# A change to a kernel

A Trainium2 kernel in raw Bass. Each change is traced through the code before it is run; then its result is given, and at the end why.

## The inputs

From the reference program:

~~~python
kernel_name = 'mk_xattn_ffn_d1_seqx_r4_db1f3e'
~~~

The reference program's inputs, by name, type and shape:

~~~text
x: float32 [32, 112, 512]
ctx_2048: float32 [32, 375, 512]
L0_xattn_q_w: float32 [512, 512]
L0_xattn_q_b: float32 [512]
L0_xattn_k_w: float32 [512, 512]
L0_xattn_k_b: float32 [512]
L0_xattn_v_w: float32 [512, 512]
L0_xattn_v_b: float32 [512]
L0_xattn_k_img_w: float32 [512, 512]
L0_xattn_k_img_b: float32 [512]
L0_xattn_v_img_w: float32 [512, 512]
L0_xattn_v_img_b: float32 [512]
L0_xattn_o_w: float32 [512, 512]
L0_xattn_o_b: float32 [512]
L0_xattn_norm_q_w: float32 [512]
L0_xattn_norm_k_w: float32 [512]
L0_xattn_norm_k_img_w: float32 [512]
L0_ffn_w_router: float32 [512]
L0_ffn_wq: float32 [512, 2048]
L0_ffn_bq: float32 [2048]
L0_ffn_wk: float32 [512, 1024]
L0_ffn_bk: float32 [1024]
L0_ffn_wv: float32 [512, 1024]
L0_ffn_bv: float32 [1024]
L0_ffn_wo: float32 [2048, 512]
L0_ffn_w_gate: float32 [512, 2048]
L0_ffn_w_up: float32 [512, 2048]
L0_ffn_w_down: float32 [2048, 512]
L0_ffn_ln1_w: float32 [512]
L0_ffn_ln2_w: float32 [512]
~~~

## The kernel

This version passes the check below. Parts that the changes do not touch are left out, as marked.

~~~python
from contextlib import ExitStack
import concourse.bass as bass
from concourse import mybir
ACT = mybir.ActivationFunctionType
ALU = mybir.AluOpType
AX = mybir.AxisListType
F32 = mybir.dt.float32
F32R = mybir.dt.float32r
BF16 = mybir.dt.bfloat16
B, L, D = 32, 112, 512
IMG, CTX = 257, 375
TXT = CTX - IMG
NH, HD = 16, 32
P = 128
KC = D // P
GH = P // HD
# ... lines 17 to 20 left out
CHUNK_C = TXT + 1
CTXC = TXT + IMG_MAIN
TOK_ROWS = (L, TXT, P, P)
KEY_AT = (None, 0, TAIL + 1, TAIL + 1 + P)
# ... lines 25 to 27 left out
CTX_PARTS = (slice(0, TXT), slice(TXT, CTXC))
CHUNKS = [(0, CHUNK_C), (CHUNK_C, P), (CHUNK_C + P, P)]
TOPK = max(1, int(L * 0.125))
S = B * TOPK
NC = S // L
BPC = B // NC
FH, FKV, FD = 16, 8, 128
FF = 2048
# ... lines 36 to 38 left out
LAG = 3
WARM = 16
MASKED = -1e30
FAR = 1000.0
# ... lines 43 to 48 stand in the diff
VALUE_TILES = [(half, c) for half in range(2) for c in range(EARLY)] + [(half, EARLY) for half in range(2)]
def build(nc, t, out):
    with ExitStack() as ctx:
        def sb(name, shape, dt=F32):
            return ctx.enter_context(nc.sbuf_tensor(name, shape, dt))
        def sem(name):
            return ctx.enter_context(nc.semaphore(name))
        ps = ctx.enter_context(nc.psum_tensor("ps", [P, 8, 512], F32))
        bank0, bank1 = ps[:, 0, :], ps[:, 1, :]
# ... lines 58 to 60 left out
        ident = sb("ident", [P, P])
# ... lines 62 to 67 left out
        later = sb("later", [L, L], BF16)
        slot_far = sb("slot_far", [L, TOPK])
        token_no = sb("token_no", [L, 1])
        token_base = sb("token_base", [L, NC])
        tok = sb("tok", [L, NC], mybir.dt.int32)
# ... lines 73 to 80 left out
        def p1(name, shape, dt=F32):
            return phase1.enter_context(nc.sbuf_tensor(name, shape, dt))
# ... lines 83 to 95 left out
        ctx_raw = p1("ctx_raw", [P, KC, CTXC])
        ctx_hi = p1("ctx_hi", [P, KC, CTXC], F32R)
        ctx_lo = p1("ctx_lo", [P, KC, CTXC], F32R)
# ... lines 99 to 103 left out
        normed_last = under_qT.enter_context(nc.sbuf_tensor("normed_last", [L, D], F32))
# ... lines 105 to 112 left out
        def qp(name, shape, dt=F32):
            return q_phase.enter_context(nc.sbuf_tensor(name, shape, dt))
# ... lines 115 to 125 left out
        v_txt = p1("v_txt", [CHUNK_C, D])
# ... lines 127 to 134 left out
        xh = p1("xh", [L, 2, D])
# ... lines 136 to 142 left out
        v_tail = xh[0:B, 0]
# ... lines 144 to 146 left out
        ones_last = p1("ones_last", [CHUNK_C, HD])
        ones_all = p1("ones_all", [P, HD])
        top = [p1(f"top{e}", [L, P]) for e in range(2)]
        topT = [p1(f"topT{e}", [P, L], F32R) for e in range(2)]
        prob_img = p1("prob_img", [P, 2, GH * L])
        nq_row = prob_img[:].rearrange("p a n -> p (a n)")[:, 0:D]
        prob = p1("prob", [P, 2, 3, GH * L])
        prob_flat = prob[:].rearrange("p a c n -> p (a c n)")
# ... lines 155 to 158 left out
        equal = p1("equal", [L, L])[:]
        chosen = p1("chosen", [L, B], BF16)
# ... lines 161 to 166 stand in the diff
        raw_weights.close()
        over_v_img = ExitStack()
        over_v_img.enter_context(nc.sbuf_tensor("ring_front", [P, 6 * FF], F32))
        x_last = over_v_img.enter_context(nc.sbuf_tensor("x_last", [L, D], F32))
        over_v_img.close()
# ... lines 172 to 193 left out
        hT_lo = over_normed.enter_context(nc.sbuf_tensor("hT_lo", [P, KC, S], F32R))
# ... lines 195 to 215 left out
        mlp.enter_context(nc.sbuf_tensor("mlp_gap", [P, FH * S - 10 * S - 4 * D], F32))
        gate_up_hi = mlp.enter_context(nc.sbuf_tensor("gate_up_hi", [P, 3, 2, KC, P], F32R))
# ... lines 218 to 221 left out
        mid_sq = over_vals.enter_context(nc.sbuf_tensor("mid_sq", [P, KC, S], F32))
        over_vals.close()
# ... lines 224 to 228 left out
        neg_top = sb("neg_top", [L, NC])
        prob_sum = sb("prob_sum", [L, NC])
# ... lines 231 to 236 stand in the diff
        over_cos_k.close()
        cos_k = sb("cos_k", [P, S])
# ... lines 239 to 242 left out
        consts_zeroed, consts_ready = sem("consts_zeroed"), sem("consts_ready")
# ... lines 244 to 247 left out
        pro_full, pro_done, vtail_stored = sem("pro_full"), sem("pro_done"), sem("vtail_stored")
        ctx_loaded, ctx_hi_done, ctx_lo_done = sem("ctx_loaded"), sem("ctx_hi_done"), sem("ctx_lo_done")
# ... lines 250 to 256 left out
        b0_full, b0_done, b1_full, b1_done = sem("b0_full"), sem("b0_done"), sem("b1_full"), sem("b1_done")
        mean_full, xT_lo_done = sem("mean_full"), sem("xT_lo_done")
        sq_done, rms_inv = sem("sq_done"), sem("rms_inv")
        scaled, turned, kq_done = sem("scaled"), sem("turned"), sem("kq_done")
        tail_step, tail_scaled, tail_turned = sem("tail_step"), sem("tail_scaled"), sem("tail_turned")
        tail_ready = sem("tail_ready")
        norms_loaded, out_rows_loaded = sem("norms_loaded"), sem("out_rows_loaded")
# ... lines 264 to 266 left out
        top_full, topT_ready, pick_loaded, pick_ready = sem("top_full"), sem("topT_ready"), sem("pick_loaded"), sem("pick_ready")
        st_full, exp_done, img_summed, tail_added = sem("st_full"), sem("exp_done"), sem("img_summed"), sem("tail_added")
        pv_full, norm_step, pv_done = sem("pv_full"), sem("norm_step"), sem("pv_done")
        oT_hi_done, oT_lo_done, xres_loaded, xres_ready = sem("oT_hi_done"), sem("oT_lo_done"), sem("xres_loaded"), sem("xres_ready")
# ... lines 271 to 273 left out
        xh_stored, out_stored, score_turned = sem("xh_stored"), sem("out_stored"), sem("score_turned")
# ... lines 275 to 277 left out
        rank_step, rank_done, chosen_ready, before_full, hot_ready = sem("rank_step"), sem("rank_done"), sem("chosen_ready"), sem("before_full"), sem("hot_ready")
        tok_full, tok_ready, rope_full, rope_ready = sem("tok_full"), sem("tok_ready"), sem("rope_full"), sem("rope_ready")
# ... lines 280 to 297 left out
        down_hi_done, down_lo_done, down_step = sem("down_hi_done"), sem("down_lo_done"), sem("down_step")
        m_hi_done, m_lo_done = sem("m_hi_done"), sem("m_lo_done")
# ... lines 300 to 323 stand in the diff
            return w[:, :, cols], lo[:, :, cols], head_hi[:, t_ % 4]
        def rotated_half(t_):
            return rows4[:, t_ % 4] if t_ < NHEAD - AMONG else rotated[:, t_ % 2]
        @block.sync
        def _(sp):
# ... lines 329 to 346 left out
            def load_tail(n):
                sp.dma_start(v_last[TXT:TXT + 1, :], vtail_dram[bass.ds(n, 1)]).then_inc(vtail_loaded, 16)
            def store(p):
                sp.wait_ge(h_ready, p + 1)
                sp.dma_start(xh_dram.rearrange("(b l) d -> b l d", b=B)[bass.ds(p, 1)].rearrange("o l d -> l (o d)"),
                             xh[:].rearrange("l a d -> l (a d)")).then_inc(xh_stored, 16)
                sp.wait_ge(out_ready, p + 1)
                sp.dma_start(out[bass.ds(p, 1)].rearrange("o l d -> l (o d)"), out_sb[:]).then_inc(out_stored, 16)
            def pre():
# ... lines 356 to 400 left out
                sp.wait_ge(ctx_lo_done, 2)
# ... lines 402 to 404 left out
                sp.wait_ge(pro_done, 2)
                sp.dma_start(vtail_dram, v_tail).then_inc(vtail_stored, 16)
# ... lines 407 to 426 stand in the diff
                sp.dma_start(bv_row[:], t["bv"].partition_broadcast(L)).then_inc(fvec_loaded, 16)
                for c in range(EARLY):
                    sp.wait_ge(gathered[c], 16)
                sp.dma_start(wk, t["wk"].rearrange("(c p) n -> p c n", p=P)).then_inc(ring_loaded[1], 16)
                store(p)
            over_batches(sp, pre, body, last)
            store(B - 1)
            sp.wait_ge(xh_stored, 16 * B)
# ... lines 435 to 446 left out
            for e in range(4):
# ... lines 448 to 450 left out
                else:
                    sp.wait_ge(mid_full, KC)
# ... lines 453 to 462 stand in the diff
                nc.gpsimd.tensor_tensor(tile_var[:, col], tile_mv[:, t_, 1:2], ln_eps[:], ALU.add).then_inc(ln1_fixed, 1)
                pool.wait_ge(ln1_fixed, 2 * t_ + 1)
# ... lines 465 to 468 left out
            def normalise_h(p):
# ... lines 470 to 475 left out
                nc.gpsimd.tensor_scalar(ln2_shift[:], ln2_mv[:, 0:1], ln2_rstd[:], -1.0, ALU.mult, ALU.mult).then_inc(ln2_fixed, 1)
                pool.wait_ge(ln2_fixed, 3 * p + 3)
                pool.sem_inc(passed, 1)
                nc.gpsimd.tensor_scalar(xh[:, 1], xh[:, 0], ln2_rstd[:], ln2_shift[:], ALU.mult, ALU.add).then_inc(h_ready, 1)
            def inverse_rms(n, k):
                pool.wait_ge(sq_done, 3 * n + k)
                nc.gpsimd.tensor_tensor(rstd1[:, k:k + 1], sq_sum[:, k:k + 1], neg_half[:], ALU.pow).then_inc(rms_inv, 1)
            def sum_image(i, g):
# ... lines 484 to 490 stand in the diff
            def residual(i):
                pool.wait_ge(xres_loaded, 16 * i + 16)
                nc.gpsimd.tensor_tensor(xh[:, 0], xh[:, 0], out_bias[:], ALU.add).then_inc(xres_ready, 1)
            def pre():
                nc.gpsimd.memset(ident[:], 0.0)
                nc.gpsimd.memset(later[:], 1.0).then_inc(consts_zeroed, 1)
                pool.wait_ge(consts_zeroed, 1)
                nc.gpsimd.affine_select(out=ident[:], in_=ident[:], compare_op=ALU.not_equal, fill=1.0, base=0,
# ... lines 499 to 539 left out
                nc.gpsimd.tensor_tensor(rstd1[0:B, 4:5], sq_sum[0:B, 4:5], rms_eps[0:B], ALU.add).then_inc(tail_step, 1)
# ... lines 541 to 544 left out
                pool.wait_ge(qp_full, NT)
                nc.gpsimd.memset(k_hi[:, :, NKEY - 1:NKEY].bitcast(F32), 0.0)
# ... lines 547 to 569 stand in the diff
            def token_roots(cols, turn):
                pool.wait_ge(sums_ready, cols.stop)
                nc.gpsimd.tensor_scalar(sums[:, cols], sums[:, cols], 1.0 / D, RMS_EPS, ALU.mult, ALU.add).then_inc(root_ready, 1)
                pool.wait_ge(root_ready, turn)
                nc.gpsimd.tensor_tensor(rstd[:, cols], sums[:, cols], neg_half[0:L].to_broadcast([L, cols.stop - cols.start]), ALU.pow).then_inc(rstd_ready, 1)
            def value_weights_lo(half, part):
# ... lines 576 to 591 stand in the diff
                pool.wait_ge(xres_loaded, 16 * i + 16)
                nc.gpsimd.tensor_tensor(x_last[:], x_last[:], out_bias[:], ALU.add).then_inc(xres_ready, 1)
# ... lines 594 to 596 left out
            over_batches(pool, pre, body, last)
# ... lines 598 to 655 left out
        def _(act):
            def split_ctx(n, part):
                cols = CTX_PARTS[part]
                if part == 0:
                    act.wait_ge(ctx_loaded, 16 * n + 16)
                nc.scalar.activation(ctx_hi[:, :, cols], ctx_raw[:, :, cols], ACT.Copy).then_inc(ctx_hi_done, 1)
# ... lines 662 to 679 left out
            def squares(n, k):
                rows = TOK_ROWS[k]
                _, done, _, slot = key_slot(n, k)
# ... lines 683 to 689 left out
            def split_kq(n):
                act.wait_ge(q_loaded, 16 * n + 16)
                nc.scalar.activation(q_hi[:], q_all[:], ACT.Copy)
                for k in range(1, 4):
                    rows = TOK_ROWS[k]
                    cols = slice(KEY_AT[k], KEY_AT[k] + rows)
                    k_turned = ps[:, 2 + k, 0:KC * rows].rearrange("p (c l) -> p c l", c=KC)
                    act.wait_ge(turned, 3 * n + k)
                    nc.scalar.activation(k_hi[:, :, cols], k_turned, ACT.Copy)
                    last = nc.scalar.activation(k_all[:, :, cols], k_turned, ACT.Copy)
# ... lines 700 to 713 stand in the diff
                dst = (v_a, v_b)[k]
                act.wait_ge(full, slot + 1)
                if not isinstance(n, int) or n:
# ... lines 717 to 724 stand in the diff
            def pre():
                def query_piece(c):
                    act.wait_ge(centred, c + 1)
                    nc.scalar.activation(w_hi["q"][:, c, :], stage[:, c // 2, D * (c % 2):D * (c % 2) + D], ACT.Copy).then_inc(piece_hi, 1)
# ... lines 729 to 737 left out
                for k in range(NT + 1):
# ... lines 739 to 757 left out
                    if k in (22, 24):
                        split_ctx(0, k // 2 - 11)
# ... lines 760 to 763 left out
                act.wait_ge(pro_done, 1)
                act.wait_ge(sq_done, 3)
# ... lines 766 to 792 stand in the diff
            def value_weights_hi(half):
                act.wait_ge(ring_loaded[0], 16)
                cols = slice(512 * half, 512 * half + 512)
                nc.scalar.activation(wv_hi[:, :, cols], wv[:, :, cols], ACT.Copy).then_inc(w_hi_done, 1)
            def token_squares(c):
                act.wait_ge(gathered[c], 16)
                if c:
                    act.wait_ge(sums_ready, c)
                nc.scalar.activation(tok_junk[:], xh_sel[:, c, 1], ACT.Square, accum_out=sums[:, c:c + 1]).then_inc(sums_ready, 1)
            def token_normed(c):
                nc.scalar.activation(normed[:, c], xh_sel[:, c, 1], ACT.Copy, scale=rstd[:, c:c + 1]).then_inc(normed_ready, 1)
            def hT_early(kc):
# ... lines 805 to 821 stand in the diff
                o_hi_part(i, 0)
                act.wait_ge(rstd_ready, 1)
                token_normed(0)
                exps(i, 3)
# ... lines 826 to 835 left out
            def weights_hi(t_):
# ... lines 837 to 841 left out
                w, _, hi = head_weights(t_)
# ... lines 843 to 940 left out
        def _(dve):
# ... lines 942 to 957 left out
            def add_bias(n, k):
                rows, bias = TOK_ROWS[k], (None, k_bias, ki_bias, ki_bias)[k]
                full, done, bank, slot = key_slot(n, k)
                dve.wait_ge(full, slot + 1)
                nc.vector.tensor_tensor(proj[0:rows, k - 1, 0:D], bank[0:rows], bias[0:rows], ALU.add).then_inc(done, 1)
            def scale_k(n, k):
                rows = TOK_ROWS[k]
                dve.wait_ge(rms_inv, 3 * n + k)
                nc.vector.scalar_tensor_tensor(proj[0:rows, k - 1, 0:D], proj[0:rows, k - 1, 0:D], rstd1[0:rows, k:k + 1],
                                               (w_txt if k == 1 else w_img)[0:rows], ALU.mult, ALU.mult).then_inc(scaled, 1)
            def tail_keys(n):
                dve.wait_ge(turned, 3 * n + 1)
                nc.vector.tensor_copy(k_hi[:, :, TAIL:TAIL + 1], k_tail[:, :, bass.ds(n, 1)])
                nc.vector.tensor_copy(k_all[:, :, TAIL:TAIL + 1], k_tail[:, :, bass.ds(n, 1)]).then_inc(k_tail_done, 1)
            def group_max(i, g):
                dve.wait_ge(s_full, 4 * i + g + 1)
                if g % 2 == 0:
                    dve.wait_ge(top_full, 2 * i - 1 + g // 2 if not isinstance(i, int) or i else 0)
                rows = top[g // 2][:].rearrange("l (j r) -> l j r", j=GH)
                nc.vector.tensor_reduce(rows[:, :, 2 * g], ps[0:L, 2:6, 0:TXT], AX.X, ALU.max)
                nc.vector.tensor_reduce(rows[:, :, 2 * g + 1], ps[0:L, 2:6, TAIL:CTX], AX.X, ALU.max).then_inc(s_done, 1)
# ... lines 979 to 985 stand in the diff
                bank = ps[:, 6 + g % 2, 0:4 * L].rearrange("p (k q) -> p k q", k=4)
                nc.vector.reciprocal(rec[:], bank[:, 2:4]).then_inc(norm_step, 1)
                dve.wait_ge(norm_step, 8 * i + 2 * g + 1)
                nc.vector.tensor_tensor(o_two[:], bank[:, 0:2], rec[:], ALU.mult).then_inc(norm_step, 1)
                dve.wait_ge(norm_step, 8 * i + 2 * g + 2)
                if g == 0 and (not isinstance(i, int) or i):
                    dve.wait_ge(oT_lo_done, i)
                nc.vector.scalar_tensor_tensor(oT[:, g], o_two[:, 0], v_bias[:, g:g + 1], o_two[:, 1], ALU.add, ALU.add).then_inc(pv_done, 1)
# ... lines 994 to 996 left out
            def add_residual(p):
                dve.wait_ge(b1_full, o_slot(p) + 1)
                dve.wait_ge(xres_ready, p + 1)
                nc.vector.tensor_tensor(xh[:, 0], bank1[0:L], xh[:, 0], ALU.add).then_inc(b1_done, 1)
            def ln2(p):
                dve.wait_ge(b1_done, o_slot(p) + 1)
                nc.vector.bn_stats(ln2_stats[:], xh[:, 0]).then_inc(ln2_step, 1)
                dve.wait_ge(ln2_step, 2 * p + 1)
                dve.sem_inc(passed, 1)
                nc.vector.bn_aggr(ln2_mv[:], ln2_stats[:]).then_inc(ln2_step, 1)
            def ranks(q):
                dve.wait_ge(score_turned, q + 1)
                score_row = ps[0:L, 7, 2 * L:3 * L]
                nc.vector.scalar_tensor_tensor(equal, score_row, score_now[:], later[:], ALU.is_equal, ALU.mult).then_inc(rank_step, 1)
                dve.wait_ge(rank_step, q + 1)
                nc.vector.scalar_tensor_tensor(equal, score_row, score_now[:], equal, ALU.is_ge, ALU.subtract,
                                               accum_out=rank[:, bass.ds(q, 1)]).then_inc(rank_done, 1)
            def score(p):
                dve.wait_ge(h_ready, p + 1)
                dve.wait_ge(out_stored, 16 * p + 16)
                nc.vector.scalar_tensor_tensor(score_junk[:], xh[:, 1], 1.0, wr[:], ALU.mult, ALU.mult,
                                               accum_out=score_now[:]).then_inc(score_ready, 1)
            def pre():
# ... lines 1020 to 1040 left out
                for k in range(1, NT):
# ... lines 1042 to 1055 left out
                    if k in (24, 26):
                        part, cols = k // 2 - 12, CTX_PARTS[k // 2 - 12]
                        dve.wait_ge(ctx_hi_done, part + 1)
                        nc.vector.tensor_tensor(ctx_lo[:, :, cols], ctx_raw[:, :, cols], ctx_hi[:, :, cols].bitcast(F32), ALU.subtract).then_inc(ctx_lo_done, 1)
                    if k == 22:
                        dve.wait_ge(vecs_loaded, 16)
                        nc.vector.tensor_tensor(v_bias[:], vecs[:, 0, :], vecs[:, 1, :], ALU.add).then_inc(vecs_ready, 1)
# ... lines 1063 to 1073 stand in the diff
                dve.wait_ge(tail_step, 3)
                nc.vector.scalar_tensor_tensor(tail_proj, tail_proj, sq_sum[0:B, 4:5], w_img[0:B], ALU.mult, ALU.mult).then_inc(tail_scaled, 1)
                dve.wait_ge(out_rows_loaded, 16 * 2)
# ... lines 1077 to 1080 left out
                dve.wait_ge(consts_ready, 3)
                tail_keys(0)
            def choose(rows, turn):
                dve.wait_ge(rank_done, rows.stop)
                nc.vector.tensor_scalar(chosen[:, rows], rank[:, rows], TOPK + 0.5, None, ALU.is_lt).then_inc(chosen_ready, 1)
# ... lines 1086 to 1139 stand in the diff
            def hT_rest(kc):
                at = FH + FKV + kc
# ... lines 1142 to 1157 stand in the diff
                normalise(i, 2)
                normalise(i, 3)
                o_rest_part(i, 2)
                o_rest_part(i, 3)
                dve.wait_ge(fvec_loaded, 16)
                dve.wait_ge(hT_full, KC)
                hT_rest(0)
                hT_rest(1)
# ... lines 1166 to 1321 left out
        def _(pe):
# ... lines 1323 to 1362 left out
            def keys(n, k):
                cols, w, rows = ((slice(0, TXT), "k", TXT), (slice(TXT, TXT + P), "k_img", P), (slice(TXT + P, CTXC), "k_img", P))[k]
                if k < 2:
                    pe.wait_ge(ctx_lo_done, 2 * n + k + 1)
                full, done, bank, slot = key_slot(n, k + 1)
                if not isinstance(n, int) or n or k == 2:
                    pe.wait_ge(done, slot)
                project(bank[0:rows], ctx_hi, ctx_lo, cols, w).then_inc(full, 1)
# ... lines 1371 to 1376 left out
            def values(n, k, chunks=range(KC)):
                cols, w, rows = ((slice(TXT, TXT + P), "v_img", P), (slice(TXT + P, CTXC), "v_img", P), (slice(0, TXT), "v", TXT))[k]
                full, done, bank, slot = value_slot(n, k)
                if 0 in chunks:
                    pe.wait_ge(done, slot)
                last = project(bank[0:rows], ctx_hi, ctx_lo, cols, w, chunks)
                if KC - 1 in chunks:
                    last.then_inc(full, 1)
            def output(i, chunks=range(KC)):
                if 0 in chunks:
                    pe.wait_ge(b1_done, o_slot(i))
                    pe.wait_ge(oT_lo_done, i + 1)
                made = project(bank1[0:L], oT_hi, oT_lo, slice(0, L), "o", chunks)
                if KC - 1 in chunks:
                    made.then_inc(b1_full, 1)
            def scores(i, g):
# ... lines 1393 to 1397 left out
                for j in range(GH):
                    head = slice(HD * j, HD * (j + 1))
                    last = nc.tensor.matmul(ps[0:L, 2 + j, 0:NKEY], q_hi[head, g, :], k_hi[head, g, :], start=True, stop=True)
                last.then_inc(s_full, 1)
            def turn_top(i, e):
# ... lines 1403 to 1409 stand in the diff
            def scores_T(i, g):
                if g == 0:
                    pe.wait_ge(s_done, 4 * i + 4)
                else:
                    pe.wait_ge(exp_done, 8 * i + 2 * g)
                if g % 2 == 0:
                    pe.wait_ge(topT_ready, 2 * i + 1 + g // 2)
                def products(c, stop):
                    at, rows = CHUNKS[c]
                    for j in range(GH):
                        head = slice(HD * j, HD * (j + 1))
                        made = nc.tensor.matmul(ps[0:rows, 2 + j, c * L:(c + 1) * L], k_all[head, g, at:at + rows], q_all[head, g, :],
# ... lines 1422 to 1427 left out
                for j in range(GH):
                    head = slice(HD * j, HD * (j + 1))
                    nc.tensor.matmul(ps[:, 2 + j, L:3 * L].rearrange("p (c q) -> p c q", c=2), pick_img[head, g, :],
                                     topT[g // 2][head, :].unsqueeze(1).to_broadcast([HD, 2, L]), start=True, stop=False)
                products(1, False)
                products(2, True).then_inc(st_full, 1)
            def weighted_values(i, g, n):
# ... lines 1435 to 1446 stand in the diff
                for slot, terms in sources:
                    for e, (left, right, rows) in enumerate(terms):
                        if slot == 2 and n is not None:
                            pe.wait_ge(tail_added, 4 * i + g + 1)
                        for j in range(GH):
                            h = GH * g + j
                            cols = slice(HD * h, HD * (h + 1)) if slot < 2 else slice(0, HD)
# ... lines 1454 to 1456 left out
            def pre():
                pe.wait_ge(consts_ready, 1)
                for _ in range(WARM):
                    nc.tensor.transpose(ps[:, 5, 0:P], ident[:], ident[:])
                weight_means()
                first_queries()
                for k in range(1, NT):
                    queries(k, 0)
                    if k >= 2:
                        turn_q(k - 2)
# ... lines 1467 to 1541 stand in the diff
                pe.wait_ge(oT_lo_done, i + g + 1)
                made = project(bank1[0:L], oT_hi, oT_lo, slice(0, L), "o", range(g, g + 1))
                if g == KC - 1:
                    made.then_inc(b1_full, 1)
# ... lines 1546 to 1569 stand in the diff
                weighted_values(i, 3, None)
                output_part(i, 0)
                output_part(i, 1)
                pe.wait_ge(normed_ready, EARLY)
                for kc in range(KC):
                    for c in range(EARLY):
                        made = nc.tensor.transpose(ps[:, 2 + kc, c * L:(c + 1) * L], normed[:, c, kc * P:(kc + 1) * P], ident[0:L, 0:L])
# ... lines 1577 to 1582 left out
            def value_tile(m, chunks=range(KC)):
# ... lines 1584 to 1588 left out
                cols, w_cols = slice(c * L, (c + 1) * L), slice(512 * half, 512 * half + 512)
# ... lines 1590 to 1799 left out
~~~

## The check

Each version is built for the chip and then run in the instruction-level simulator with its race detector on. The run must end, and the outputs must be finite and agree with the reference within bounds. A version can fail by a data race, a semaphore race, a deadlock, NaN or inf, wrong values, a read of memory that it has not written, or a refusal by the build. The simulator fills memory that was never written with NaN and refuses most reads of bytes that still belong to an earlier tile.

## Change 1, to the kernel above

~~~diff
--- before.py
+++ after.py
@@ -43,6 +43,7 @@
 EARLY = NC - 1
 EARLY_B = EARLY * BPC
 RANK_BANK = (None, 6, 0)
+RANK_COL = (None, 2 * L, 0)
 HEADS = [*range(FH, FH + FKV), *range(FH)]
 NHEAD = FH + FKV
 AMONG = LAG + 1
@@ -161,6 +162,8 @@
         before = p1("before", [L, B])
         slot_hot = p1("slot_hot", [L, B, TOPK])
         tok_junk = p1("tok_junk", [L, D], BF16)
+        third_img = p1("third_img", [P, 2, GH * L])
+        prob_img_keys = (prob[:, 0, 1:3, :], prob[:, 1, 1:3, :], third_img[:])
         phase1.close()
         raw_weights = ExitStack()
         ring = [raw_weights.enter_context(nc.sbuf_tensor(f"ring{j}", [P, 4 * FF], F32)) for j in range(3)]
@@ -231,6 +234,9 @@
         ones_col = sb("ones_col", [P, 1])
         table_warm = sb("table_warm", [L, 1])
         over_cos_k = ExitStack()
+        third_txt = over_cos_k.enter_context(nc.sbuf_tensor("third_txt", [P, GH * L], F32))
+        prob_txt_keys = (prob[:, 0, 0, :], prob[:, 1, 0, :], third_txt[:])
+        over_cos_k.close()
         attn_lo = over_cos_k.enter_context(nc.sbuf_tensor("attn_lo", [P, 2, S], F32R))
         over_cos_k.close()
         rotated = over_cos_k.enter_context(nc.sbuf_tensor("rotated", [P, 2, S], F32))
@@ -300,24 +306,31 @@
         block = ctx.enter_context(nc.Block())
         def key_slot(n, k):
             if k == 2:
-                return b1_full, b1_done, bank1, 3 * n - 1 if not isinstance(n, int) or n else 0
-            return b0_full, b0_done, bank0, 4 * n + k // 2
+                return b0_full, b0_done, bank0, 3 * n
+            after_text = k // 3
+            early = isinstance(n, int) and n < 2
+            return b1_full, b1_done, bank1, 3 * n + after_text if early else 4 * n - 2 + after_text
         def value_slot(n, k):
-            if k == 1:
-                return b1_full, b1_done, bank1, 3 * n if not isinstance(n, int) or n else 1
-            return b0_full, b0_done, bank0, 4 * n + 2 + k // 2
+            if k == 2:
+                return b1_full, b1_done, bank1, 4 * n + 1 if not isinstance(n, int) or n else 2
+            return b0_full, b0_done, bank0, 3 * n + 1 + k
         def o_slot(i):
-            return 3 * i + 4 if not isinstance(i, int) or i < B - 1 else 3 * B - 1
+            return 4 * i + 8 if not isinstance(i, int) or i < B - 2 else 3 * B + 30 + i - (B - 2)
         def over_batches(eng, pre, body, last):
             pre()
-            body(0, 1, 2, None)
-            body(1, 2, 3, 0)
+            body(0, 1, 2, None, None)
+            body(1, 2, 3, 0, None)
             with eng.Fori(2, B - 2) as i:
-                body(i, i + 1, i + 2, i - 1)
-            body(B - 2, B - 1, None, B - 3)
-            last(B - 1, B - 2)
+                body(i, i + 1, i + 2, i - 1, i - 2)
+            body(B - 2, B - 1, None, B - 3, B - 4)
+            last(B - 1, B - 2, B - 3)
+        def prob_of(g):
+            return prob_txt_keys[g % 3], prob_img_keys[g % 3]
         PIECES = 2 * len(W)
         PIECE_AT = {5 * j // 2: j + 2 for j in range(PIECES - 2)}
+        def rank_cols(turn, cols):
+            at = RANK_COL[turn]
+            return ps[0:L, RANK_BANK[turn], at + cols.start:at + cols.stop]
         def head_weights(t_):
             h = HEADS[t_]
             w, lo, cols = (wq, wq_lo, slice(h * FD, (h + 1) * FD)) if h < FH else (wk, wk_lo, slice((h - FH) * FD, (h - FH + 1) * FD))
@@ -407,20 +420,29 @@
                 sp.wait_ge(vtail_stored, 16)
                 sp.wait_ge(consts_ready, 3)
                 load_tail(0)
-            def body(i, n, m, p):
+            def load_xres(p):
+                sp.dma_start(xh[:, 0], t["x"][bass.ds(p, 1)].rearrange("o t d -> t (o d)")).then_inc(xres_loaded, 16)
+            def body(i, n, m, p, q):
+                if p is not None:
+                    sp.wait_ge(pv_full, 4 * i)
+                    load_tail(i)
+                if q is not None:
+                    store(q)
+                    sp.wait_ge(xh_stored, 16 * q + 16)
+                if p is not None:
+                    load_xres(p)
                 if m is not None:
                     sp.wait_ge(ctx_lo_done, 2 * m)
                     load_ctx(m)
-                if p is not None:
-                    store(p)
-                    sp.wait_ge(xh_stored, 16 * i)
-                sp.dma_start(xh[:, 0], t["x"][bass.ds(i, 1)].rearrange("o t d -> t (o d)")).then_inc(xres_loaded, 16)
                 sp.wait_ge(st_full, 4 * i + 4)
                 load_q(n)
-                sp.wait_ge(pv_full, 4 * n)
-                load_tail(n)
-            def last(i, p):
-                sp.wait_ge(b1_full, value_slot(i, 1)[3] + 1)
+            def last(i, p, q):
+                sp.wait_ge(pv_full, 4 * i)
+                load_tail(i)
+                store(q)
+                sp.wait_ge(xh_stored, 16 * q + 16)
+                load_xres(p)
+                sp.wait_ge(b0_full, value_slot(i, 1)[3] + 1)
                 sp.wait_ge(xres_ready, i)
                 sp.dma_start(x_last[:], t["x"][bass.ds(i, 1)].rearrange("o t d -> t (o d)")).then_inc(xres_loaded, 16)
                 sp.wait_ge(scaled, 3 * i + 3)
@@ -453,10 +475,10 @@
                 sp.dma_start(w_down[:, 4 * e:4 * e + 4], t["w_down"].rearrange("(c p) n -> p c n", p=P)[:, 4 * e:4 * e + 4]).then_inc(ring_loaded[2], 16)
         @block.gpsimd
         def _(pool):
-            def split_ctx(n):
-                for part, cols in enumerate(CTX_PARTS):
-                    pool.wait_ge(ctx_hi_done, 2 * n + part + 1)
-                    nc.gpsimd.tensor_tensor(ctx_lo[:, :, cols], ctx_raw[:, :, cols], ctx_hi[:, :, cols].bitcast(F32), ALU.subtract).then_inc(ctx_lo_done, 1)
+            def split_ctx(n, part):
+                cols = CTX_PARTS[part]
+                pool.wait_ge(ctx_hi_done, 2 * n + part + 1)
+                nc.gpsimd.tensor_tensor(ctx_lo[:, :, cols], ctx_raw[:, :, cols], ctx_hi[:, :, cols].bitcast(F32), ALU.subtract).then_inc(ctx_lo_done, 1)
             def invert_spread(t_):
                 col = slice(t_, t_ + 1)
                 pool.wait_ge(ln1_step, 2 * t_ + 2)
@@ -484,7 +506,8 @@
                 pool.wait_ge(exp_done, 8 * i + 2 * g + 2)
                 if not isinstance(i, int) or i or g >= 2:
                     pool.wait_ge(pv_full, 4 * i + g - 1)
-                nc.gpsimd.tensor_tensor(prob_img[:, g % 2], prob[:, g % 2, 1, :], prob[:, g % 2, 2, :], ALU.add).then_inc(img_summed, 1)
+                image = prob_of(g)[1]
+                nc.gpsimd.tensor_tensor(prob_img[:, g % 2], image[:, 0, :], image[:, 1, :], ALU.add).then_inc(img_summed, 1)
             def output(p):
                 pool.wait_ge(score_ready, p + 1)
                 nc.gpsimd.tensor_tensor(out_sb[:], xh[:, 0], xh[:, 1], ALU.add).then_inc(out_ready, 1)
@@ -547,23 +570,24 @@
                 nc.gpsimd.memset(k_all[:, :, NKEY - 1:NKEY], 0.0)
                 nc.gpsimd.memset(v_txt[:], 0.0)
                 nc.gpsimd.memset(v_last[:], 0.0).then_inc(consts_ready, 1)
-            def body(i, n, m, p):
-                split_ctx(n)
-                if p is not None:
-                    normalise_h(p)
+            def body(i, n, m, p, q):
+                split_ctx(n, 0)
+                if q is not None:
+                    output(q)
+                split_ctx(n, 1)
+                sum_image(i, 0)
                 inverse_rms(n, 1)
-                if p is not None:
-                    output(p)
-                sum_image(i, 0)
+                if p is None:
+                    pool.wait_ge(out_rows_loaded, 16 * 2)
+                else:
+                    residual(p)
+                sum_image(i, 1)
                 inverse_rms(n, 2)
-                sum_image(i, 1)
                 inverse_rms(n, 3)
                 sum_image(i, 2)
                 sum_image(i, 3)
-                if p is None:
-                    pool.wait_ge(out_rows_loaded, 16 * 2)
-                pool.wait_ge(tail_added, 4 * i + 4)
-                residual(i)
+                if p is not None:
+                    normalise_h(p)
             def gather(c):
                 nc.gpsimd.indirect_dma_start(xh_sel[:, c].rearrange("l a d -> l (a d)"), None, xh_dram[0:EARLY_B * L] if c < EARLY else xh_dram,
                                              bass.IndirectOffsetOnAxis(ap=tok[:, c:c + 1], axis=0)).then_inc(gathered[c], 16)
@@ -576,16 +600,18 @@
                 pool.wait_ge(w_hi_done, half + 1)
                 at = (slice(None), slice(2 * part, 2 * part + 2), slice(512 * half, 512 * half + 512))
                 return nc.gpsimd.tensor_tensor(wv_lo[at], wv[at], wv_hi[at].bitcast(F32), ALU.subtract)
-            def last(i, p):
+            def last(i, p, q):
                 pool.wait_ge(tok_ready, 1)
                 pool.wait_ge(xh_stored, 16 * EARLY_B)
                 pool.wait_ge(scaled, 3 * i + 3)
                 pool.wait_ge(k_tail_done, i + 1)
                 for c in range(EARLY):
                     gather(c)
+                output(q)
                 pool.wait_ge(oT_lo_done, i)
                 value_weights_lo(0, 0)
                 value_weights_lo(0, 1).then_inc(w_lo_done, 1)
+                residual(p)
                 normalise_h(p)
                 token_roots(slice(0, EARLY), 1)
                 output(p)
@@ -700,14 +726,17 @@
                 last.then_inc(kq_done, 1)
             def turn_top(i, e):
                 act.wait_ge(top_full, 2 * i + e + 1)
-                nc.scalar.activation(topT[e][:], ps[:, 7, e * L:(e + 1) * L], ACT.Copy).then_inc(topT_ready, 1)
+                nc.scalar.activation(topT[e][:], ps[:, 6, e * L:(e + 1) * L], ACT.Copy).then_inc(topT_ready, 1)
             def exps(i, g):
+                text, image = prob_of(g)
                 act.wait_ge(st_full, 4 * i + g + 1)
-                if g >= 2:
-                    act.wait_ge(pv_full, 4 * i + g - 1)
-                nc.scalar.activation(prob[0:CHUNK_C, g % 2, 0, :].rearrange("p (j q) -> p j q", j=GH),
+                if g == 3:
+                    act.wait_ge(pv_full, 4 * i + 1)
+                elif not isinstance(i, int) or i:
+                    act.wait_ge(pv_full, 4 * i)
+                nc.scalar.activation(text[0:CHUNK_C].rearrange("p (j q) -> p j q", j=GH),
                                      ps[0:CHUNK_C, 2:6, 0:L], ACT.Exp).then_inc(exp_done, 1)
-                nc.scalar.activation(prob[:, g % 2, 1:3, :].rearrange("p c (j q) -> p j c q", j=GH),
+                nc.scalar.activation(image.rearrange("p c (j q) -> p j c q", j=GH),
                                      ps[:, 2:6, L:3 * L].rearrange("p j (c q) -> p j c q", c=2), ACT.Exp).then_inc(exp_done, 1)
             def value_image(n, k):
                 full, done, bank, slot = value_slot(n, k)
@@ -717,8 +746,9 @@
                     act.wait_ge(pv_full, 4 * n)
                 nc.scalar.activation(dst[:], bank, ACT.Copy).then_inc(done, 1)
             def value_text(i):
-                act.wait_ge(b0_full, 4 * i + 4)
-                nc.scalar.activation(v_txt[0:TXT], bank0[0:TXT], ACT.Copy).then_inc(b0_done, 1)
+                full, done, bank, slot = value_slot(i, 2)
+                act.wait_ge(full, slot + 1)
+                nc.scalar.activation(v_txt[0:TXT], bank[0:TXT], ACT.Copy).then_inc(done, 1)
             def o_hi(i):
                 act.wait_ge(pv_done, 4 * i + 4)
                 nc.scalar.activation(oT_hi[:], oT, ACT.Copy).then_inc(oT_hi_done, 1)
@@ -766,27 +796,25 @@
                 nc.scalar.activation(sq_junk[0:B, 0:D], tail_proj, ACT.Square, scale=D ** -0.5, accum_out=sq_sum[0:B, 4:5]).then_inc(tail_step, 1)
                 act.wait_ge(consts_ready, 3)
                 split_kq(0)
-                value_image(0, 0)
-            def body(i, n, m, p):
+            def body(i, n, m, p, q):
+                value_image(i, 0)
+                value_text(i)
+                split_ctx(n, 0)
+                act.wait_ge(b0_full, value_slot(i, 1)[3] + 1)
+                split_ctx(n, 1)
                 value_image(i, 1)
+                turn_top(i, 0)
+                turn_top(i, 1)
+                exps(i, 0)
                 if p is not None:
                     o_hi(p)
-                else:
-                    act.wait_ge(consts_ready, 3)
-                value_text(i)
-                split_ctx(n, 0)
-                split_ctx(n, 1)
-                turn_top(i, 0)
                 squares(n, 1)
-                turn_top(i, 1)
-                exps(i, 0)
+                exps(i, 1)
                 squares(n, 2)
-                exps(i, 1)
                 squares(n, 3)
                 exps(i, 2)
                 exps(i, 3)
                 split_kq(n)
-                value_image(n, 0)
             def o_hi_part(i, g):
                 act.wait_ge(pv_done, 4 * i + g + 1)
                 nc.scalar.activation(oT_hi[:, g], oT[:, g], ACT.Copy).then_inc(oT_hi_done, 1)
@@ -805,17 +833,18 @@
                 act.wait_ge(hT_full, kc + 1)
                 at = FH + FKV + kc
                 nc.scalar.activation(hT_hi[:, kc, 0:EARLY * L], ps[:, 2 + kc, 0:EARLY * L], ACT.Copy, scale=fvec[:, at:at + 1]).then_inc(hT_hi_done, 1)
-            def last(i, p):
-                value_image(i, 1)
+            def last(i, p, q):
+                value_image(i, 0)
                 o_hi(p)
                 value_weights_hi(0)
+                value_text(i)
                 value_weights_hi(1)
+                turn_top(i, 0)
                 token_squares(0)
-                turn_top(i, 0)
+                value_image(i, 1)
+                token_squares(1)
                 turn_top(i, 1)
-                token_squares(1)
                 exps(i, 0)
-                value_text(i)
                 token_squares(2)
                 exps(i, 1)
                 exps(i, 2)
@@ -979,7 +1008,7 @@
             def add_tail(i, g):
                 dve.wait_ge(img_summed, 4 * i + g + 1)
                 last_rows = slice(P - HD, CHUNK_C)
-                nc.vector.scalar_tensor_tensor(prob_img[last_rows, g % 2], prob[last_rows, g % 2, 0, :], ones_last[last_rows, 0:1],
+                nc.vector.scalar_tensor_tensor(prob_img[last_rows, g % 2], prob_of(g)[0][last_rows], ones_last[last_rows, 0:1],
                                                prob_img[last_rows, g % 2], ALU.mult, ALU.add).then_inc(tail_added, 1)
             def normalise(i, g):
                 dve.wait_ge(pv_full, 4 * i + g + 1)
@@ -1063,11 +1092,11 @@
                     add_q_bias(k)
                 dve.wait_ge(rows_loaded, 16 * 2)
                 dve.wait_ge(rows_ready, 1)
+                add_bias(0, 2)
                 add_bias(0, 1)
-                add_bias(0, 2)
                 scale_k(0, 1)
+                scale_k(0, 2)
                 add_bias(0, 3)
-                scale_k(0, 2)
                 scale_k(0, 3)
                 dve.wait_ge(pro_full, 1)
                 nc.vector.tensor_tensor(tail_proj, ps[0:B, 7, :], ki_bias[0:B], ALU.add).then_inc(pro_done, 1)
@@ -1086,54 +1115,58 @@
             def place(rows, turn):
                 dve.wait_ge(before_full, turn)
                 dve.wait_ge(chosen_ready, turn)
-                nc.vector.scalar_tensor_tensor(before[:, rows], chosen[:, rows], -FAR, ps[0:L, RANK_BANK[turn], rows], ALU.mult, ALU.add).then_inc(hot_ready, 1)
+                nc.vector.scalar_tensor_tensor(before[:, rows], chosen[:, rows], -FAR, rank_cols(turn, rows), ALU.mult, ALU.add).then_inc(hot_ready, 1)
                 dve.wait_ge(hot_ready, 2 * turn - 1)
                 many = [L, rows.stop - rows.start, TOPK]
                 nc.vector.tensor_tensor(slot_hot[:, rows], before[:, rows].unsqueeze(2).to_broadcast(many),
                                         slot_far[:].unsqueeze(1).to_broadcast(many), ALU.is_equal).then_inc(hot_ready, 1)
             def tokens(chunks, turn):
                 dve.wait_ge(tok_full, turn)
-                nc.vector.tensor_tensor(tok[:, chunks], ps[0:L, RANK_BANK[turn], B + chunks.start:B + chunks.stop], token_base[:, chunks], ALU.add).then_inc(tok_ready, 1)
-            def body(i, n, m, p):
+                nc.vector.tensor_tensor(tok[:, chunks], rank_cols(turn, slice(B + chunks.start, B + chunks.stop)), token_base[:, chunks], ALU.add).then_inc(tok_ready, 1)
+            def body(i, n, m, p, q):
                 group_max(i, 0)
                 if m is None:
                     dve.wait_ge(topk_loaded, 16 * 3)
                     choose(slice(0, EARLY_B), 1)
+                group_max(i, 1)
+                if p is not None:
+                    normalise(p, 2)
+                else:
+                    dve.wait_ge(pro_full, 2)
+                    nc.vector.tensor_copy(v_tail, ps[0:B, 6, :]).then_inc(pro_done, 1)
+                group_max(i, 2)
+                if q is not None:
+                    score(q)
+                group_max(i, 3)
+                if p is not None:
+                    normalise(p, 3)
+                add_bias(n, 1)
                 if p is not None:
                     o_rest(p)
-                group_max(i, 1)
-                if p is not None:
-                    add_residual(p)
-                group_max(i, 2)
-                if p is None:
-                    dve.wait_ge(pro_full, 2)
-                    nc.vector.tensor_copy(v_tail, ps[0:B, 6, :]).then_inc(pro_done, 1)
-                if p is not None:
-                    ln2(p)
+                add_tail(i, 0)
+                if q is not None:
+                    ranks(q)
+                scale_k(n, 1)
+                add_bias(n, 2)
                 if m is None:
                     place(slice(0, EARLY_B), 1)
-                group_max(i, 3)
-                add_bias(n, 1)
-                if p is not None:
-                    score(p)
-                add_bias(n, 2)
+                scale_k(n, 2)
+                add_tail(i, 1)
+                add_bias(n, 3)
                 if m is None:
                     tokens(slice(0, EARLY), 1)
-                scale_k(n, 1)
-                add_tail(i, 0)
-                add_bias(n, 3)
-                scale_k(n, 2)
-                if p is not None:
-                    ranks(p)
                 normalise(i, 0)
-                add_tail(i, 1)
                 scale_k(n, 3)
                 normalise(i, 1)
                 add_tail(i, 2)
+                tail_keys(n)
+                if p is not None:
+                    add_residual(p)
+                    ln2(p)
                 add_tail(i, 3)
-                normalise(i, 2)
-                tail_keys(n)
-                normalise(i, 3)
+                if m is None:
+                    normalise(i, 2)
+                    normalise(i, 3)
             def o_rest_part(i, g):
                 dve.wait_ge(oT_hi_done, i + g + 1)
                 nc.vector.tensor_tensor(oT_lo[:, g], oT[:, g], oT_hi[:, g].bitcast(F32), ALU.subtract).then_inc(oT_lo_done, 1)
@@ -1142,16 +1175,18 @@
                 dve.wait_ge(hT_hi_done, kc + 1)
                 nc.vector.scalar_tensor_tensor(hT_lo[:, kc, 0:EARLY * L], ps[:, 2 + kc, 0:EARLY * L], fvec[:, at:at + 1],
                                                hT_hi[:, kc, 0:EARLY * L].bitcast(F32), ALU.mult, ALU.subtract).then_inc(hT_ready, 1)
-            def last(i, p):
+            def last(i, p, q):
                 group_max(i, 0)
                 o_rest(p)
                 group_max(i, 1)
+                score(q)
                 group_max(i, 2)
+                group_max(i, 3)
                 add_residual(p)
-                group_max(i, 3)
                 ln2(p)
+                ranks(q)
+                normalise(i, 0)
                 score(p)
-                normalise(i, 0)
                 normalise(i, 1)
                 o_rest_part(i, 0)
                 o_rest_part(i, 1)
@@ -1403,7 +1438,11 @@
                 pe.wait_ge(s_done, 4 * i + 2 * e + 2)
                 if e:
                     pe.wait_ge(topT_ready, 2 * i + 1)
-                nc.tensor.transpose(ps[:, 7, e * L:(e + 1) * L], top[e][:], ident[0:L, 0:L]).then_inc(top_full, 1)
+                if not isinstance(i, int) or i:
+                    pe.wait_ge(pv_done, 4 * i - 1)
+                else:
+                    pe.wait_ge(pro_done, 2)
+                nc.tensor.transpose(ps[:, 6, e * L:(e + 1) * L], top[e][:], ident[0:L, 0:L]).then_inc(top_full, 1)
             def turn_score(p):
                 pe.wait_ge(score_ready, p + 1)
                 nc.tensor.transpose(ps[0:L, 7, 2 * L:3 * L], score_now[:].to_broadcast([L, L]), ident[0:L, 0:L]).then_inc(score_turned, 1)
@@ -1435,12 +1474,14 @@
                 pe.wait_ge(exp_done, 8 * i + 2 * g + 2)
                 if g == 0:
                     pe.wait_ge(vtail_loaded, 16 * i + 16)
-                    pe.wait_ge(b0_done, 4 * i + 4)
-                    pe.wait_ge(b1_done, value_slot(i, 1)[3] + 1)
-                if g >= 2:
+                    for k in (1, 2):
+                        _, done, _, slot = value_slot(i, k)
+                        pe.wait_ge(done, slot + 1)
+                if g >= 2 or not isinstance(i, int) or i:
                     pe.wait_ge(pv_done, 4 * i + g - 1)
                 bank = 6 + g % 2
-                p_c, p_a, p_b = (prob[:, g % 2, c, :] for c in range(3))
+                p_c, image = prob_of(g)
+                p_a, p_b = image[:, 0, :], image[:, 1, :]
                 image_sum = ((ones_all, prob_img[:, g % 2], P),) if n is not None else ((ones_last, p_c, CHUNK_C), (ones_all, p_a, P), (ones_all, p_b, P))
                 sources = ((0, ((v_last, p_c, CHUNK_C), (v_a, p_a, P), (v_b, p_b, P))), (1, ((v_txt, p_c, CHUNK_C),)),
                            (3, ((ones_txt, p_c, CHUNK_C),)), (2, image_sum))
@@ -1467,75 +1508,77 @@
                     queries(k, 1)
                 pe.wait_ge(piece_lo, PIECES)
                 pe.wait_ge(qp_done, NT - 1)
-                keys(0, 0)
+                keys(0, 1)
                 turn_q(NT - 2)
                 pe.wait_ge(qp_done, NT)
-                keys(0, 1)
+                keys(0, 0)
                 turn_q(NT - 1)
+                values(0, 0)
                 keys(0, 2)
                 pe.wait_ge(tail_split, 2)
                 project(ps[0:B, 7, :], k_tail_hi, k_tail_lo, slice(0, B), "k_img").then_inc(pro_full, 1)
                 pe.wait_ge(q_copied, NT)
                 for k in range(1, 4):
                     turn(0, k)
-                values(0, 0)
                 pe.wait_ge(tail_scaled, 1)
                 for c in range(KC):
                     last = nc.tensor.transpose(ps[:, 7, c * B:(c + 1) * B], tail_proj[:, c * P:(c + 1) * P], ident[0:B, 0:B])
                 last.then_inc(tail_turned, 1)
-                values(0, 1)
                 pe.wait_ge(tail_ready, 1)
                 pe.wait_ge(pick_ready, 1)
             hot = slot_hot[:].rearrange("l b k -> l (b k)")
             def count_before(rows, turn):
                 pe.wait_ge(chosen_ready, turn)
-                nc.tensor.matmul(ps[0:L, RANK_BANK[turn], rows], later[:], chosen[:, rows], start=True, stop=True).then_inc(before_full, 1)
+                nc.tensor.matmul(rank_cols(turn, rows), later[:], chosen[:, rows], start=True, stop=True).then_inc(before_full, 1)
             def find_tokens(chunks, turn):
                 pe.wait_ge(hot_ready, 2 * turn)
                 for c in chunks:
-                    made = nc.tensor.matmul(ps[0:L, RANK_BANK[turn], B + c:B + c + 1], hot[:, c * L:(c + 1) * L], token_no[:], start=True, stop=True)
+                    made = nc.tensor.matmul(rank_cols(turn, slice(B + c, B + c + 1)), hot[:, c * L:(c + 1) * L], token_no[:], start=True, stop=True)
                 made.then_inc(tok_full, 1)
-            def body(i, n, m, p):
+            def body(i, n, m, p, q):
                 scores(i, 0)
-                values(i, 2)
-                scores(i, 1)
                 if p is not None:
-                    output(p)
+                    weighted_values(p, 2, n)
+                    weighted_values(p, 3, n)
                 else:
                     project(ps[0:B, 6, :], k_tail_hi, k_tail_lo, slice(0, B), "v_img").then_inc(pro_full, 1)
+                scores(i, 1)
+                values(i, 2)
                 scores(i, 2)
-                if p is not None:
+                values(i, 1)
+                turn_top(i, 0)
+                scores(i, 3)
+                keys(n, 0)
+                turn_top(i, 1)
+                scores_T(i, 0)
+                keys(n, 1)
+                if q is not None:
                     pe.wait_ge(pv_done, 4 * i)
+                    turn_score(q)
                 if m is None:
+                    pe.wait_ge(topT_ready, 2 * i + 2)
                     count_before(slice(0, EARLY_B), 1)
-                turn_top(i, 0)
-                keys(n, 0)
-                scores(i, 3)
-                keys(n, 1)
+                scores_T(i, 1)
+                keys(n, 2)
                 if m is None:
                     find_tokens(range(EARLY), 1)
-                turn_top(i, 1)
-                scores_T(i, 0)
-                keys(n, 2)
-                if p is not None:
-                    pe.wait_ge(topT_ready, 2 * i + 2)
-                    turn_score(p)
-                scores_T(i, 1)
+                scores_T(i, 2)
                 if m is None:
                     pe.wait_ge(tok_ready, 1)
                 weighted_values(i, 0, n)
-                values(n, 0, range(0, 2))
-                scores_T(i, 2)
-                if p is not None:
-                    pe.wait_ge(rank_done, i)
+                if q is not None:
+                    pe.wait_ge(rank_done, q + 1)
                 weighted_values(i, 1, n)
                 scores_T(i, 3)
-                values(n, 0, range(2, 4))
-                weighted_values(i, 2, n)
-                weighted_values(i, 3, n)
+                if p is not None:
+                    output(p)
+                pe.wait_ge(exp_done, 8 * i + 8)
                 for k in range(1, 4):
                     turn(n, k)
-                values(n, 1)
+                if m is None:
+                    weighted_values(i, 2, n)
+                    weighted_values(i, 3, n)
+                values(n, 0)
             def output_part(i, g):
                 if g == 0:
                     pe.wait_ge(b1_done, o_slot(i))
@@ -1546,24 +1589,29 @@
             def fill(bank, turns):
                 for _ in range(turns):
                     nc.tensor.transpose(ps[:, bank, 0:P], ident[:], ident[:])
-            def last(i, p):
+            def last(i, p, q):
                 scores(i, 0)
-                values(i, 2, range(0, 2))
+                values(i, 2, range(0, 3))
                 scores(i, 1)
+                values(i, 2, range(3, 4))
+                values(i, 1, range(0, 2))
+                scores(i, 2)
+                turn_top(i, 0)
+                values(i, 1, range(2, 3))
                 output(p, range(0, 2))
-                scores(i, 2)
-                pe.wait_ge(pv_done, 4 * i)
-                turn_top(i, 0)
+                scores(i, 3)
+                values(i, 1, range(3, 4))
                 output(p, range(2, 4))
-                scores(i, 3)
-                values(i, 2, range(2, 4))
                 turn_top(i, 1)
                 scores_T(i, 0)
-                pe.wait_ge(b1_done, o_slot(p) + 1)
-                fill(1, 10)
+                pe.wait_ge(pv_done, 4 * i)
+                turn_score(q)
+                pe.wait_ge(b0_done, value_slot(i, 1)[3] + 1)
+                fill(0, 10)
                 scores_T(i, 1)
                 weighted_values(i, 0, None)
                 scores_T(i, 2)
+                pe.wait_ge(rank_done, q + 1)
                 weighted_values(i, 1, None)
                 scores_T(i, 3)
                 weighted_values(i, 2, None)
~~~

### Trace

1. The diff, hunk by hunk.
- `RANK_COL`: turn-1 ranking, in bank 6 as before, moves to columns from 2L = 224.
- `third_img` [P,2,448] is added at the end of phase1, and `third_txt` [P,448] over `cos_k`. `prob_of(g)` picks slot g % 3.
- `key_slot`, `value_slot`, `o_slot` are renumbered; bodies gain q.
- SP: `load_tail(i)`, `store(q)` and `load_xres(p)` open each body.
- Pool: `split_ctx` is taken by part; `output(q)` is early, `residual(p)` mid-body, `normalise_h(p)` at the end.
- ACT: tops come from bank 6, `exps` has new waits, and `value_image(i, 0)` moves into the body.
- DVE: normalises 2 and 3 move to the next body; `score` and `ranks` lag by two.
- PE: `weighted_values(p, 2/3)` move to the next body, `output(p)` to the end, and the value projections are reordered.

2. Bank 1 slots, counted in PE order. Pre has keys(0,0) = 0 and keys(0,2) = 1. Body 0 has values(0,2) = 2 and keys(1,·) = 3, 4. Body 1 has values 4·1+1 = 5, keys(2,·) = 4·2-2 = 6 and 7, output(0) = 8 = `o_slot(0)`. Body 2 has 9, 10, 11, 12. Body 30 has 121, 122, 123 and output(29) = 4·29+8 = 124. In last, values(31,2) = 125, output(30) = 96+30 = 126, output_part = 127. No number is skipped or doubled.

3. Bank 0: keys(n,1) = 3n, values(n,0) = 3n+1, values(n,1) = 3n+2. PE issues keys(0,1) then values(0,0) in pre, values(0,1) in body 0, keys(1,1), values(1,0). Last ends with slot 95. DVE's `add_bias(0, 2)` now comes first, so `b0_done` 1 precedes values(0,0). keys(0,1) keeps the `qp_done` NT-1 wait that bank 0's first key use had, and keys(0,0) keeps NT for bank 1.

4. Can `exps` overwrite probabilities in use? exps(i,0) takes slot 0, last read by group (i-1,3); `pv_full, 4 * i` covers it. exps(i,1) and exps(i,2) take slots last read by (i-1,1) and (i-1,2), covered too. exps(i,3) takes slot 0 from (i,0), covered by `pv_full, 4 * i + 1`. Pool and DVE readers are behind `tail_added`, which PE waits for before `pv_full`. For `prob_img`, `4 * i + g - 1` covers group g-2.

5. Bank 6. `turn_top` waits `pv_done, 4 * i - 1`, which is normalise(i-1,2), its last reader; in body 0 it waits `pro_done, 2`. Turn 1 waits `topT_ready, 2 * i + 1`. weighted_values(i,0) follows scores_T(i,2), which waited topT_ready 2i+2. In body 30, `count_before` waits `topT_ready, 2 * i + 2`, `find_tokens` waits hot_ready 2, and `tok_ready, 1` precedes weighted_values(30,0). DVE, ACT and PE are therefore separated on this bank.

6. Bank 7. turn_score(q) follows `pv_done, 4 * i`, meaning normalise(i-1,3) is done. weighted_values(i,1) waits `rank_done, q + 1`. In bodies 0 and 1 q is None. In body 1 weighted_values(i,0) and (i,1) wait pv_done 4i-1 and 4i, which are normalise(i-1,2) and normalise(i-1,3) on banks 6 and 7; in body 0 they have no such wait, and bank 7 is behind `tail_ready, 1`.

7. Banks 2 to 5: `turn` writes banks 3 to 5 and no longer follows weighted_values(i,3). The added `exp_done, 8 * i + 8` orders it after the last exp read.

8. Value tiles of batch p are still needed in body i. `value_image(i, ·)` waits `pv_full, 4 * n` for nonzero n. `value_text` waits for a PE product issued after weighted_values(p,3); MATMULs complete in program order by the Trainium skill's TensorE page, so v_txt is free. `load_tail(i)` waits `pv_full, 4 * i`. Body 0's dropped `consts_ready, 3` wait stands in ACT's pre before `split_kq(0)`.

9. Context tiles. ACT split part 0 follows value_text, so values(i,2) has ended. Part 1 follows `b0_full` 3i+3, so values(i,1) has ended. Pool's low parts follow ctx_hi_done, and load_ctx(m) follows ctx_lo_done 2m.

10. Is there a cycle in a middle body? DVE reaches score(q) after group_max(i,2), needing only scores(i,2). Pool output(q) follows, then split_ctx(n,1), which keys(n,1) needs. SP store(q) follows out_ready, then load_xres(p), then residual(p). ACT o_hi(p) needs normalise(p,3), issued before `add_bias(n, 1)`. ranks(q) needs turn_score after keys(n,1), whose b0_done 3n comes from value_image(i,1). scale_k(n,1) needs squares(n,1), whose add_bias is earlier. tail_keys(n) needs turned 3n+1, after output(p), which needs oT_lo_done from o_rest(p) and b1_done 4i+4 from add_bias(n,3). All of these are earlier on DVE. No cycle appears.

11. The xh buffer. load_xres(p) follows out_ready q+1 and xh_stored 16q+16, so xh[:,0] is free. v_tail was stored before `vtail_stored, 16`. normalise_h(p) follows output(q), which had waited score_ready. Pool's removed `tail_added` wait could matter for `out_bias`, but residual(0) is now in body 1, behind inverse_rms and so behind DVE's later add_bias. Loads number 31 plus x_last, matching 16·31+16.

12. Last. DVE order is score(29), group_max(3), add_residual(30), ln2, ranks(29). Pool runs output(29), then residual(30); SP stores 29 between. PE output(30) waits b1_done 126 from value_text, which ACT reaches after value_weights_hi(0). PE's `rank_done` wait stands after weighted_values(31,0), and ranks(29) itself waits for turn_score, behind add_residual(30) and ln2 on DVE, whose output(30) PE issues earlier. fill(0, 10) waits b0_done 96. Ranks 0..28 come from bodies, 29 in last, and 30 and 31 remain as before. choose(0:24) in body 30 has 28 ranks done. Closed.

13. Overlays. x_last lies over "v_img" bytes, and SP now waits b0_full 96, values(31,1)'s count. `value_weights_hi(0)` now runs before values(31,1) has ended; where `wv_hi` lies is left out. What stands beside `third_img`, and when `cos_k` is first written, is left out as well. No printed line shows an overlap, and a space total cannot be formed.

14. Operands: `third_txt` is 448 fp32, the size of `cos_k` (S = 448). Only rows 0:119 are written and only those are read. Pool reads SBUF only.

15. Weighing: no printed line yields a fault. The riskiest new access is exps(i,2) writing the third slot without a wait on the current body's groups; `act.wait_ge(pv_full, 4 * i)` closes it. The hidden overlays carry the remaining risk, as a race. The forecast is a pass.

Verdict before the run: it passes the check (chance of passing: 70 in 100).

### Result

The version passed the check. It also gave the right result on a Trainium2 chip.

## Why change 1 passed

A near version failed with a data race:

~~~text
PsumBankConflict: PSUM bank conflict (core 0): Activation READ(ps) and the earlier PE WRITE(ps) both use PSUM bank 3, partitions 0-31, and nothing orders them: the earlier instruction is PE instruction #766 and engine Activation is only synchronized with PE instructions through #762.
Prior Instruction I-5130 :  PE Matmult out=[dt.float32@ps_set+1890:[[4096, 128], [1, 118]]] in=[dt.float32@ident_set:[[128, 118], [1, 118]], dt.float32@proj_set+384:[[1539, 118], [1, 128]]] start_tensor_calc=True stop_tensor_calc=True is_transpose=True tile_size=(128, 128) tile_position=(0, 0)  update:S[turned]++1
[cut]
~~~

From that version to this one:

~~~diff
--- before.py
+++ after.py
@@ -1573,9 +1573,10 @@
                 if p is not None:
                     output(p)
+                pe.wait_ge(exp_done, 8 * i + 8)
+                for k in range(1, 4):
+                    turn(n, k)
                 if m is None:
                     weighted_values(i, 2, n)
                     weighted_values(i, 3, n)
-                for k in range(1, 4):
-                    turn(n, k)
                 values(n, 0)
             def output_part(i, g):
~~~

`turn` writes PSUM banks 3 to 5, because its result is read at `ps[:, 2 + k, 0:KC * rows]`. `exps(i, 3)` reads `ps[:, 2:6, ...]` on the Scalar engine. In the old order `weighted_values(i, 3, n)` stood before `turn`, and its `exp_done, 8 * i + 2 * g + 2` came to 8i+8, the last exponential of the batch. This change moves that call to the next body, except where `m is None`. The strongest remaining exponential wait on the path is in `scores_T(i, 3)`, at 8i+6. It covers only groups 0 to 2.

The added `pe.wait_ge(exp_done, 8 * i + 8)` before `turn` restores the order. The near version lacked it, and in bodies where `m` is not None `turn` came straight after `output(p)`, or after `scores_T(0, 3)` in body 0, where `p` is None. The message names a PE transpose of `proj` that updates `turned`, 118 columns wide, which is the text `turn(n, 1)` in bank 3. PE instruction #766 conflicts with an Activation read ordered only through #762. The read is likely `exps(i, 3)`; the message does not name it.

The rule comes from the message and from the Trainium skill's PSUM page: two engines on one bank and quadrant need an ordering, even at different columns. That page gives a hardware collision error when such accesses overlap; the near version on a chip is not run.

The trace in hindsight. The forecast was right. Step 7 decided it: the new wait puts `turn` after the last exponential read.

Step 10 is false in "needing only scores(i,2)". Before `group_max(i, 2)` DVE also runs `normalise(p, 2)`, which waits `pv_full` 4p+3, and `score(q)` itself waits `h_ready` q+1 and `out_stored` 16q+16. PE issues `weighted_values(p, 2, n)` earlier, so the conclusion of no cycle stands.

Step 5 is false for `last` in "weighted_values(i,0) follows scores_T(i,2)": there `weighted_values(i, 0, None)` stands before `scores_T(i, 2)`. Bank 6 is still ordered, because it waits `exp_done` 8i+2 and ACT runs `turn_top(i, 1)` before `exps(i, 0)`.

Step 15 ranked `exps(i,2)` as the riskiest access; the near run puts the break at `turn` in bank 3. The slot counts (124, 126, 127; 95; 28 ranks) recount correctly. Step 13 rested on left-out lines about the overlays of `third_img`, `cos_k`, `wv_hi` and `x_last`; the pass shows no conflict there in the simulator.

To carry over. When a consumer such as `weighted_values` moves to a later iteration, list the waits it carried for the instructions that used to follow it. Check that each later PSUM write still waits for the other engine's last read of the same bank.
